# A change to a kernel

A Trainium2 kernel in raw Bass for eight cores. Each change is traced through the code before it is run; then its result is given, and at the end why.

## The inputs

From the reference program:

~~~python
kernel_name = 'mk_seq_preln_d2_jaxref_1024_8afe0c'
~~~

The reference program's inputs, by name, type and shape, before any split over the cores:

~~~text
L0_attn_x: float32 [8, 2048, 1024]
L0_attn_W_DQ: float32 [512, 64]
L0_attn_W_UQ: float32 [64, 512]
L0_attn_W_DKV: float32 [1024, 64]
L0_attn_W_UKV: float32 [128, 1024]
L0_attn_W_QR: float32 [64, 64]
L0_attn_W_KR: float32 [64, 64]
L0_attn_W_O: float32 [64, 64]
L0_attn_q_norm_w: float32 [64]
L0_attn_k_norm_w: float32 [64]
L0_ffn_weight: float32 [1024, 1024]
L1_attn_W_dq: float32 [256, 1024]
L1_attn_W_uq: float32 [1024, 256]
L1_attn_W_dkv: float32 [256, 1024]
L1_attn_W_uk: float32 [1024, 256]
L1_attn_W_uv: float32 [1024, 256]
L1_attn_W_o: float32 [1024, 1024]
L1_ffn_W1: float32 [1024, 4096]
L1_ffn_b1: float32 [4096]
L1_ffn_quantum_phases: float32 [4096]
L1_ffn_quantum_weights_real: float32 [4096]
L1_ffn_quantum_weights_imag: float32 [4096]
L1_ffn_W2: float32 [4096, 1024]
L1_ffn_b2: float32 [1024]
~~~

## The kernel

This version passes the check below. Parts that the changes do not touch are left out, as marked.

~~~python
import math
import numpy as np
import concourse.bass as bass
import concourse.mybir as mybir
from concourse.bass_utils import run_bass_kernel_spmd
F32 = mybir.dt.float32
BF16 = mybir.dt.bfloat16
AF = mybir.ActivationFunctionType
OP = mybir.AluOpType
AX = mybir.AxisListType
T = 2048
D = 1024
NCH = 8
NQ = 4
QW = 512
NKC = 16
HD = 64
RMS_EPS = 1.1920929e-07
LN_EPS = 1e-5
DFF = 4096
# ... lines 21 to 26 stand in the diff
SBANK = (0, 1, 4, 5)
PBANK = (2, 3, 7)
class Sig:
    def __init__(self, nc, name, counted, known):
        self.sem = nc.semaphore(name).__enter__()
# ... lines 32 to 37 stand in the diff
        self.n += 16
        self.counted[(self.name, *step)] = self.n
        return self.sem, 16
    def at(self, *step):
        return self.sem, self.known[(self.name, *step)] if self.known else 1
def blocks():
    return [(h, qq, kc) for h in range(16) for qq in range(NQ) for kc in range(4 * qq + 4)]
BLK = blocks()
# ... lines 46 to 51 left out
class Kernel:
    def __init__(self, known):
        self.nc = bass.Bass("TRN2", target_bir_lowering=False)
        self.counted = {}
# ... lines 56 to 58 left out
    def sig(self, name):
        return Sig(self.nc, name, self.counted, self.known)
    def declare_dram(self):
        self.dr = {}
        for name, shape, dt in (
# ... lines 64 to 69 left out
                ("wuv1", [D, 256], F32), ("wo1T", [D, D], F32), ("w1p", [DFF, D], F32),
                ("w2", [DFF, D], F32), ("b1", [32, 128], F32), ("th1", [32, 128], F32),
                ("qwr", [32, 128], F32), ("qwi", [32, 128], F32), ("b2", [8, 128], F32),
                ("ident", [128, 128], F32), ("mask", [128, 4 * QW], BF16),
                ("identb", [128, 128], BF16), ("all1", [128, 128], F32),
                ("one1", [1, 128], F32), ("ones2b", [128, 2], F32), ("onesb2", [2, 128], F32)):
            self.dr[name] = self.nc.dram_tensor(name, shape, dt, kind="ExternalInput").ap()
        self.y_out = self.nc.dram_tensor("y_out", [T, D], F32, kind="ExternalOutput").ap()
    def sb(self, name, shape, dt=F32):
        return self.nc.alloc_sbuf_tensor(name, list(shape), dt)
    def ov(self, name, shape, dt, off):
# ... lines 81 to 87 stand in the diff
        self.I128 = self.sb("I128", [128, 128])
        self.ALL1 = self.sb("ALL1", [128, 128])
        self.ONES2B = self.sb("ONES2B", [128, 2])
        self.ONESB2 = self.sb("ONESB2", [2, 128])
        self.ONE1 = self.sb("ONE1", [1, 128])
        self.SM = self.sb("SM", [128, 64])
        self.ROWS = self.sb("ROWS", [2, QW])
        self.SC = [self.sb(f"SC_{i}", [128, QW]) for i in range(4)]
        self.RBF = self.sb("RBF", [128, QW])
        self.TMPE = self.sb("TMPE", [128, QW])
        self.I128B = self.sb("I128B", [128, 128], BF16)
        self.VEC = self.sb("VECL", [128, 192])
        self.TR32 = self.sb("TR32", [32, 128])
        self.base = self.nc.sbuf_top - 104 * K
        self.PS = [self.nc.alloc_psum_tensor(f"PS{i}", [128, QW], F32) for i in range(8)]
# ... lines 103 to 145 left out
        self.CKV = [self.ov(f"CKV{i}", [128, T], F32, i * 8 * K) for i in range(2)]
        self.UU = [self.ov(f"UU{i}", [128, T], F32, 16 * K + i * 8 * K) for i in range(2)]
        self.WA = [self.ov(f"L1W{i}", [128, T], F32, 48 * K + i * 8 * K) for i in range(2)]
        self.WUQT = self.ov("WUQT", [128, T], F32, 94 * K)
        self.QP = self.ov("QP", [128, T], F32, 48 * K)
        self.KHD = self.ov("KHD", [128, T], F32, 56 * K)
        self.VFA1 = self.ov("VFA1", [128, T], F32, 64 * K)
        self.VFB1 = self.ov("VFB1", [128, T], F32, 72 * K)
        self.XNH = self.ov("XNH", [128, 8 * QW], BF16, 0)
# ... lines 155 to 165 stand in the diff
        self.const_ld = self.sig("const_ld")
        self.w0a_ld = self.sig("w0a_ld")
        self.diag_ld = self.sig("diag_ld")
        self.wpa_ld, self.wpb_ld = self.sig("wpa_ld"), self.sig("wpb_ld")
        self.wtr_ld = [self.sig(f"wtr_ld{i}") for i in range(2)]
# ... lines 171 to 179 stand in the diff
        for i in range(16):
            e.dma_start(out=self.TM[i][:], in_=self.dr["x_in"][128 * i:128 * (i + 1), :]).then_inc(*self.x_ld[i].up16("x"))
        e.dma_start(out=self.I128[:, :], in_=self.dr["ident"][:, :]).then_inc(*self.ident_ld.up16("i"))
        for nm, dst in (("mask", self.MSK), ("all1", self.ALL1), ("one1", self.ONE1), ("ones2b", self.ONES2B),
                        ("onesb2", self.ONESB2), ("identb", self.I128B)):
            e.dma_start(out=dst[:, :], in_=self.dr[nm][:, :]).then_inc(*self.const_ld.up16("all"))
    def pe_entry(self, e):
        e.wait_ge(*self.ident_ld.at("i"))
        for c in range(NCH):
            for g in range(4):
# ... lines 190 to 192 left out
                for j in range(4):
                    tt = 4 * g + j
                    if c == 0:
                        e.wait_ge(*self.x_ld[tt].at("x"))
# ... lines 197 to 199 left out
    def dve_entry(self, e):
        for c in range(NCH):
            for g in range(4):
                n = 4 * c + g
                e.wait_ge(*self.pe.at("xT", n))
                e.tensor_copy(self.X[c][:, QW * g:QW * (g + 1)], self.PS[g % 2][:]).then_inc(*self.dve.up("x", n))
    def pe_ln(self, e, ln, qq):
        cols = slice(QW * qq, QW * (qq + 1))
        if qq:
            e.wait_ge(*self.act.at("ln_m2", ln, qq - 1))
        for c in range(NCH):
            e.matmul(self.PS[4][:], self.ALL1[:], self.X[c][:, cols], start=(c == 0), stop=(c == 7)).then_inc(*self.pe.up("ln_s", ln, qq, c))
            e.wait_ge(*self.act.at("ln_sq", ln, qq, c))
            e.matmul(self.PS[5][:], self.ALL1[:], self.SC[c % 2][:], start=(c == 0), stop=(c == 7)).then_inc(*self.pe.up("ln_q", ln, qq, c))
    def act_ln(self, e, ln, qq):
        cols = slice(QW * qq, QW * (qq + 1))
        for c in range(NCH):
# ... lines 217 to 220 left out
            e.activation(self.SC[c % 2][:], self.X[c][:, cols], AF.Square).then_inc(*self.act.up("ln_sq", ln, qq, c))
        e.wait_ge(*self.pe.at("ln_q", ln, qq, 7))
        e.activation(self.MU[:, cols], self.PS[4][:], AF.Identity, scale=1.0 / D).then_inc(*self.act.up("mu", ln, qq))
        if qq:
            e.wait_ge(*self.act.at("rb", ln, qq - 1))
        e.activation(self.SC[2][:], self.PS[5][:], AF.Identity, scale=1.0 / D).then_inc(*self.act.up("ln_m2", ln, qq))
        e.wait_ge(*self.act.at("mu", ln, qq))
        e.activation(self.SC[3][:], self.MU[:, cols], AF.Square).then_inc(*self.act.up("ln_mu2", ln, qq))
# ... lines 229 to 231 left out
        e.activation(self.RBC[:, cols], self.SC[3][:], AF.Exp, scale=-0.5).then_inc(*self.act.up("rb", ln, qq))
    def dve_ln(self, e, ln, qq):
        e.wait_ge(*self.act.at("ln_mu2", ln, qq))
        e.tensor_tensor(self.SC[2][:], self.SC[2][:], self.SC[3][:], OP.subtract).then_inc(*self.dve.up("ln_sub", ln, qq))
        e.wait_ge(*self.dve.at("ln_sub", ln, qq))
        e.tensor_single_scalar(self.SC[2][:], self.SC[2][:], LN_EPS, OP.add).then_inc(*self.dve.up("ln_var", ln, qq))
    def pe_head(self, e, L, h, kt, qt, vt, rows):
        half = h % 2
        hs_ctx, hs_z = (HI, LO) if half else (LO, HI)
        for qq in range(NQ):
# ... lines 242 to 244 left out
            for kc in range(kcmax + 2):
                if kc < kcmax:
# ... lines 247 to 255 left out
                    mm.then_inc(*self.pe.up("S", L, n))
# ... lines 257 to 268 left out
    def pe_ctx(self, e, L, w):
# ... lines 270 to 273 left out
        e.matmul(self.PS[6][hs_ctx, :], self.I128[hs_z, hs_z], self.RBF[hs_z, :], start=True, stop=True).then_inc(*self.pe.up("rzT", L, w))
    def act_head(self, e, L, h, col):
# ... lines 276 to 279 left out
        for qq in range(NQ):
            kcmax = 4 * qq + 4
            w = 4 * h + qq
            for kc in range(kcmax):
# ... lines 284 to 286 left out
                e.wait_ge(*self.pe.at("S", L, n))
                e.activation(self.E32[kc % 3][:], self.PS[SBANK[n % 4]][:], AF.Exp, bias=negc).then_inc(*self.act.up("exp", L, n))
# ... lines 289 to 291 left out
            e.activation(self.TMPE[hs_z, :], self.PS[PBANK[w % 3]][hs_z, :], AF.Ln).then_inc(*self.act.up("lnz", L, w))
            e.wait_ge(*self.act.at("lnz", L, w))
            e.activation(self.RBF[hs_z, :], self.TMPE[hs_z, :], AF.Exp, scale=-1.0).then_inc(*self.act.up("rz", L, w))
# ... lines 295 to 300 left out
    def dve_ctx(self, e, L, w):
        h, qq = w // 4, w % 4
# ... lines 303 to 305 left out
        e.tensor_copy(self.RBF[hs, :], self.PS[6][hs, :]).then_inc(*self.dve.up("rzc", L, w))
        e.wait_ge(*self.dve.at("rzc", L, w))
        e.tensor_tensor(self.TMPE[hs, :], self.PS[PBANK[w % 3]][hs, :], self.RBF[hs, :], OP.mult).then_inc(*self.dve.up("ctx", L, w))
        e.wait_ge(*self.dve.at("ctx", L, w))
        e.tensor_tensor(x, x, self.TMPE[hs, :], OP.add).then_inc(*self.dve.up("xadd", L, w))
    def dve_bound(self, e, L, h, qt, kt, col):
        e.tensor_reduce(self.SC[0][:, 0:1], qt[:, 0:T], AX.X, OP.max, apply_absolute_value=True).then_inc(*self.dve.up("bq", L, h))
        e.tensor_reduce(self.SC[0][:, 1:2], kt[:, 0:T], AX.X, OP.max, apply_absolute_value=True).then_inc(*self.dve.up("bk", L, h))
        e.wait_ge(*self.act.at("bnorm", L, h))
        e.tensor_tensor(self.SC[0][:, 6:7], self.SC[0][:, 4:5], self.SC[0][:, 5:6], OP.mult).then_inc(*self.dve.up("bprod", L, h))
        e.wait_ge(*self.dve.at("bprod", L, h))
        e.tensor_scalar(self.SM[:, col:col + 1], self.SC[0][:, 6:7], 43.0, -1.0, OP.min, OP.mult).then_inc(*self.dve.up("negc", L, h))
# ... lines 318 to 325 left out
    def sp_l0a(self, e):
        for nm, dst, cols in (("wdq", self.W_DQ, 64), ("wuqT", self.W_UQ, 64), ("wdkv", self.W_DKV, 64), ("wukvT", self.W_UKV, 128)):
            for ch in range(self.dr[nm].shape[0] // 128):
                e.dma_start(out=dst[:, cols * ch:cols * (ch + 1)], in_=self.dr[nm][128 * ch:128 * (ch + 1), :]).then_inc(*self.w0a_ld.up16("all"))
        for hs in (LO, HI):
            for nm, dst in (("wqrT", self.W_QR), ("wkrT", self.W_KR), ("woT", self.W_O)):
                e.dma_start(out=dst[hs, :], in_=self.dr[nm][:, :]).then_inc(*self.w0a_ld.up16("all"))
            for nm, col in (("qnw", 0), ("knw", 1)):
                e.dma_start(out=self.SM[hs, col:col + 1], in_=self.dr[nm][0:1, :]).then_inc(*self.w0a_ld.up16("all"))
        e.wait_ge(*self.dve.at("diag"))
        for tn, c0 in ((self.EQT, 0), (self.EKT, 64), (self.WOE2, 128)):
            e.dma_start(out=tn[64:128, 64:128], in_=self.STG[:, c0:c0 + 64]).then_inc(*self.diag_ld.up16("all"))
# ... lines 338 to 360 left out
        for tn, c0 in ((self.EQT, 0), (self.EKT, 64), (self.WOE2, 128)):
# ... lines 362 to 459 left out
    def dve_l0a(self, e, c):
        if c:
            e.wait_ge(*self.pe.at("PV", 0, 80 * c - 1))
        for i in range(11):
# ... lines 464 to 473 left out
                    e.tensor_copy(self.VFB[:, 128 * kc + 64:128 * (kc + 1)], self.PS[2 + kc % 2][:, 64:128]).then_inc(*self.dve.up("V", c, kc))
# ... lines 475 to 480 left out
            if 2 <= i <= 9:
# ... lines 482 to 484 left out
                rb = self.RSBP[k % 2]
# ... lines 486 to 573 left out
        for tt in range(16):
# ... lines 575 to 588 left out
        for qq in range(NQ):
# ... lines 590 to 614 left out
            e.tensor_copy(self.AT[m][:], self.PS[2][0:128, 0:256]).then_inc(*self.dve.up("at", m))
# ... lines 616 to 650 left out
        for tt in range(16):
# ... lines 652 to 675 left out
        for qq in range(NQ):
# ... lines 677 to 709 left out
    def pool_l0f(self, e):
        e.wait_ge(*self.pe.at("vef", 1, 1))
        e.wait_ge(*self.act.at("rb", 1, 3))
        for tt in range(16):
            cols = slice(128 * tt, 128 * (tt + 1))
            for ci in range(4):
# ... lines 716 to 719 left out
                e.wait_ge(*self.pool.at("xs", tt, ci))
                e.tensor_tensor(d, d, self.RBC[:, cols], OP.mult).then_inc(*self.pool.up("xt", 1, tt, ci))
        for qq in range(NQ):
            cols = slice(QW * qq, QW * (qq + 1))
            e.wait_ge(*self.dve.at("rab", qq))
            for cp in range(0, NCH, 2):
# ... lines 726 to 731 left out
                for j in range(2):
                    d = self.XN[:, QW * j:QW * (j + 1)]
                    e.tensor_tensor(d, self.X[cp + j][:, cols], self.MU[:, cols], OP.subtract).then_inc(*self.pool.up("qs", qq, cp, j))
                    e.wait_ge(*self.pool.at("qs", qq, cp, j))
                    e.tensor_tensor(d, d, self.RBC[:, cols], OP.mult).then_inc(*self.pool.up("qn", qq, cp, j))
# ... lines 737 to 741 left out
            for m in range(NCH):
                e.wait_ge(*self.dve.at("ff0", qq, m))
                e.tensor_tensor(self.X[m][:, cols], self.X[m][:, cols], self.SC[2 + m % 2][:], OP.add).then_inc(*self.pool.up("ff0", qq, m))
    def act_l0f(self, e):
        e.wait_ge(*self.dve.at("sm30"))
        for qq in range(NQ):
            for cp in range(0, NCH, 2):
# ... lines 749 to 753 left out
                e.activation(self.U[:], self.XN[:], AF.Identity, bias=self.SM[:, 30:31], scale=1.0).then_inc(*self.act.up("u", qq, cp))
                e.wait_ge(*self.act.at("u", qq, cp))
                e.activation(self.R[:], self.U[:], AF.Copy).then_inc(*self.act.up("r", qq, cp))
    def sp_l1a(self, e):
        e.wait_ge(*self.act.at("rb", 2, 3))
        e.wait_ge(*self.pool.at("ff0", 3, 7))
        for nm, dst in (("wdq1T", self.WA[0]), ("wdkv1T", self.WA[1])):
            for ch in range(8):
                e.dma_start(out=dst[:, 256 * ch:256 * (ch + 1)], in_=self.dr[nm][128 * ch:128 * (ch + 1), :]).then_inc(*self.w1a_ld.up16("down"))
        for ch in range(2):
            e.dma_start(out=self.WUQT[:, 1024 * ch:1024 * (ch + 1)], in_=self.dr["wuq1T"][128 * ch:128 * (ch + 1), :]).then_inc(*self.w1b_ld.up16("up"))
        for k, (nm, nch) in enumerate((("b1", 32), ("b2", 8), ("qwr", 32), ("th1", 32), ("qwi", 32))):
            if k:
                e.wait_ge(*self.pe.at("vecT", k - 1))
            e.dma_start(out=self.TR32[0:nch, :], in_=self.dr[nm][0:nch, :]).then_inc(*self.tr_ld.up16(k))
    def pe_l1a_down(self, e):
        e.wait_ge(*self.w1a_ld.at("down"))
        for qq in range(NQ):
# ... lines 772 to 779 left out
    def dve_l1a_down(self, e):
        for qq in range(NQ):
            cols = slice(QW * qq, QW * (qq + 1))
            for c in range(NCH):
# ... lines 784 to 787 left out
                e.tensor_tensor(self.SC[0][:], self.X[c][:, cols], self.MU[:, cols], OP.subtract).then_inc(*self.dve.up("xs1", qq, c))
                e.wait_ge(*self.dve.at("xs1", qq, c))
                e.tensor_tensor(self.SC[0][:], self.SC[0][:], self.RBC[:, cols], OP.mult).then_inc(*self.dve.up("xn1", qq, c))
# ... lines 791 to 802 left out
    def pe_l1a(self, e, c):
# ... lines 804 to 808 left out
        if c == 2:
            for k, (c0, nch) in enumerate(((64, 32), (96, 8), (104, 32), (0, 32), (32, 32))):
# ... lines 811 to 813 left out
                e.transpose(self.PS[7][0:128, 0:nch], self.TR32[0:nch, :], self.I128[0:nch, 0:nch]).then_inc(*self.pe.up("vecT", k))
        for qq in range(NQ):
# ... lines 816 to 818 left out
        for qq in range(NQ):
# ... lines 820 to 823 left out
        for kc in range(NKC):
# ... lines 825 to 840 left out
        for qq in range(NQ):
            e.wait_ge(*self.pe.at("q1", c, qq))
            e.tensor_copy(self.QP[:, QW * qq:QW * (qq + 1)], self.PS[2 + qq][:]).then_inc(*self.dve.up("q1", c, qq))
        for qq in range(NQ):
            e.wait_ge(*self.pe.at("k1", c, qq))
            e.tensor_copy(self.KHD[:, QW * qq:QW * (qq + 1)], self.PS[2 + qq][:]).then_inc(*self.dve.up("k1", c, qq))
        for kc in range(NKC):
# ... lines 848 to 862 left out
    def dve_l1f_prologue(self, e):
        V, S = self.VEC, self.SC[1]
        for k, (c0, nch) in enumerate(((64, 32), (96, 8), (104, 32), (0, 32), (32, 32))):
            e.wait_ge(*self.pe.at("vecT", k))
            e.tensor_copy(V[:, c0:c0 + nch], self.PS[7][0:128, 0:nch]).then_inc(*self.dve.up("vec", k))
        e.wait_ge(*self.dve.at("vec", 4))
        e.tensor_copy(S[:, 96:128], V[:, 0:32]).then_inc(*self.dve.up("tsin"))
        e.wait_ge(*self.dve.at("tsin"))
        e.tensor_copy(V[:, 136:168], S[:, 96:128]).then_inc(*self.dve.up("ts2"))
# ... lines 872 to 874 left out
        e.tensor_scalar(V[:, 136:168], S[:, 96:128], 1.0, PI_F / 2.0, OP.mult, OP.add).then_inc(*self.dve.up("ts3"))
        e.wait_ge(*self.dve.at("ts3"))
        self.dve_rred(e, 136, "cos")
        e.wait_ge(*self.act.at("cos"))
        e.tensor_tensor(self.SC[2][:, 32:64], self.SC[2][:, 0:32], V[:, 32:64], OP.mult)
        e.tensor_tensor(self.SC[3][:, 32:64], self.SC[3][:, 0:32], V[:, 104:136], OP.mult).then_inc(*self.dve.up("ph_a"))
        e.wait_ge(*self.dve.at("ph_a"))
        e.tensor_tensor(self.SC[2][:, 32:64], self.SC[2][:, 32:64], self.SC[3][:, 32:64], OP.add).then_inc(*self.dve.up("ph_b"))
        e.wait_ge(*self.dve.at("ph_b"))
        e.scalar_tensor_tensor(V[:, 32:64], self.SC[2][:, 32:64], 0.1, V[:, 32:64], OP.mult, OP.mult)
# ... lines 885 to 902 stand in the diff
        e.scalar_tensor_tensor(V[:, c0:c0 + 32], S[:, 64:96], -TPI_LO, V[:, c0:c0 + 32], OP.mult, OP.add).then_inc(*self.dve.up(nm, "lo"))
        e.wait_ge(*self.dve.at(nm, "lo"))
    def act_l1f_prologue(self, e):
        e.wait_ge(*self.dve.at("sin", "lo"))
        e.activation(self.SC[2][:, 0:32], self.VEC[:, 136:168], AF.Sin).then_inc(*self.act.up("sin"))
        e.wait_ge(*self.dve.at("cos", "lo"))
        e.activation(self.SC[3][:, 0:32], self.VEC[:, 136:168], AF.Sin).then_inc(*self.act.up("cos"))
# ... lines 910 to 1113 stand in the diff
        e.wait_ge(*self.dve.at("x", 31))
        for qq in range(NQ):
            self.pe_ln(e, 0, qq)
        self.pe_l0a_weights(e)
        e.wait_ge(*self.act.at("rb", 0, 3))
        for c in range(NCH):
            self.pe_l0a(e, c)
        e.wait_ge(*self.dve.at("xadd", 0, 63))
        for qq in range(NQ):
            self.pe_ln(e, 1, qq)
        e.wait_ge(*self.act.at("rb", 1, 3))
        self.pe_l0f(e)
        e.wait_ge(*self.pool.at("ff0", 3, 7))
        for qq in range(NQ):
            self.pe_ln(e, 2, qq)
        e.wait_ge(*self.act.at("rb", 2, 3))
        self.pe_l1a_down(e)
        for c in range(NCH):
            self.pe_l1a(e, c)
        e.wait_ge(*self.dve.at("xadd", 1, 63))
        for qq in range(NQ):
# ... lines 1135 to 1141 stand in the diff
            self.act_ln(e, 0, qq)
        for c in range(NCH):
            self.act_l0a(e, c)
        e.wait_ge(*self.dve.at("xadd", 0, 63))
        for qq in range(NQ):
            self.act_ln(e, 1, qq)
        self.act_l0f(e)
        e.wait_ge(*self.pool.at("ff0", 3, 7))
        for qq in range(NQ):
            self.act_ln(e, 2, qq)
        for c in range(NCH):
            self.act_l1a(e, c)
        e.wait_ge(*self.dve.at("xadd", 1, 63))
        for qq in range(NQ):
            self.act_ln(e, 3, qq)
        self.act_l1f(e)
    def run_dve(self, e):
        self.dve_entry(e)
        for qq in range(NQ):
            self.dve_ln(e, 0, qq)
        e.wait_ge(*self.act.at("rb", 0, 3))
# ... lines 1163 to 1165 left out
        for qq in range(NQ):
            self.dve_ln(e, 1, qq)
        e.wait_ge(*self.act.at("rb", 1, 3))
        self.dve_l0f(e)
        for qq in range(NQ):
            self.dve_ln(e, 2, qq)
        e.wait_ge(*self.act.at("rb", 2, 3))
        self.dve_l1a_down(e)
        for c in range(NCH):
            self.dve_l1a(e, c)
        for qq in range(NQ):
# ... lines 1177 to 1183 stand in the diff
        self.pool_l0f(e)
        self.pool_l1f(e)
    def run_sp(self, e):
        self.sp_entry(e)
        self.sp_l0a(e)
# ... lines 1189 to 1195 stand in the diff
            block.tensor(self.run_pe)
            block.vector(self.run_dve)
            block.scalar(self.run_act)
            block.gpsimd(self.run_pool)
            block.sync(self.run_sp)
        return self.nc
def build_program():
    first = Kernel({})
    first.build()
    return Kernel(first.counted).build()
# ... lines 1206 to 1265 left out
def kernel(**inputs):
    nc = _get_nc()
    in_maps = [_host_inputs(inputs, c) for c in range(8)]
    res = run_bass_kernel_spmd(nc, in_maps, core_ids=list(range(8)))
    return np.stack([r["y_out"] for r in res.results]).astype(np.float32)
~~~

## The check

Each version is built for the chip and then run in the instruction-level simulator with its race detector on. The run must end, and the outputs must be finite and agree with the reference within bounds. A version can fail by a data race, a semaphore race, a deadlock, NaN or inf, wrong values, a read of memory that it has not written, or a refusal by the build. The simulator fills memory that was never written with NaN and refuses most reads of bytes that still belong to an earlier tile.

## Change 1, to the kernel above

~~~diff
--- before.py
+++ after.py
@@ -21,6 +21,9 @@
 FCW = 128
 NFC = DFF // FCW
 PI_F = float(np.float32(math.pi))
+MAGIC = 12582912.0
+INV2PI = float(np.float32(1.0 / (2.0 * math.pi)))
+SIN_SCALE = 6.2831845
 TPI_HI = float(np.float32(2.0 * math.pi))
 TPI_LO = float(np.float32(2.0 * math.pi - float(np.float32(2.0 * math.pi))))
 LO, HI = slice(0, 64), slice(64, 128)
@@ -32,6 +35,7 @@
         self.name, self.counted, self.known, self.n = name, counted, known, 0
     def up(self, *step):
         self.n += 1
+        assert (self.name, *step) not in self.counted
         self.counted[(self.name, *step)] = self.n
         return self.sem, 1
     def up16(self, *step):
@@ -81,7 +85,8 @@
         return self.nc.alloc_sbuf_tensor_at(name, list(shape), dt, offset=self.base + off)
     def allocate(self):
         K = 1024
-        self.X = [self.sb(f"X{c}", [128, T]) for c in range(NCH)]
+        self.XA = self.sb("XA", [128, NCH, T])
+        self.X = [self.XA[:, c, :] for c in range(NCH)]
         self.MU = self.sb("MU", [128, T])
         self.RBC = self.sb("RBC", [128, T])
         self.E32 = [self.sb(f"E32_{i}", [128, QW]) for i in range(3)]
@@ -155,11 +160,12 @@
         self.XNL = self.ov("XNL", [128, 8 * QW], BF16, 8 * K)
         self.ACH = self.ov("ACH", [128, 32 * QW], BF16, 16 * K)
         self.ACL = self.ov("ACL", [128, 32 * QW], BF16, 48 * K)
-        self.W1F = [self.ov(f"W1F{i}", [128, 1024], F32, 80 * K + i * 4096) for i in range(2)]
-        self.WH = [self.ov(f"W1H{i}", [128, 1024], BF16, 88 * K + i * 4096) for i in range(2)]
-        self.WL = [self.ov(f"W1L{i}", [128, 1024], BF16, 90 * K + i * 4096) for i in range(2)]
-        self.W2F = [self.ov(f"W2F{i}", [128, 1024], F32, 96 * K + i * 4096) for i in range(2)]
-        self.XO = [self.ov(f"XO{i}", [128, 1024], F32, 40 * K + i * 4096) for i in range(2)]
+        self.WF = [self.ov(f"WF{i}", [128, 1024], F32, 80 * K + i * 4096) for i in range(3)]
+        self.WH = [self.ov(f"WH{i}", [128, 1024], BF16, 92 * K + i * 2048) for i in range(3)]
+        self.WL = [self.ov(f"WL{i}", [128, 1024], BF16, 98 * K + i * 2048) for i in range(3)]
+        self.TB = [self.E32[0], self.E32[1], self.E32[2], self.RBF]
+        self.FB = [self.TMPE, self.SC[0]]
+        self.XT = [self.SC[1], self.SC[2]]
     def signals(self):
         self.x_ld = [self.sig(f"x_ld{i}") for i in range(16)]
         self.ident_ld = self.sig("ident_ld")
@@ -171,9 +177,8 @@
         self.rowr_ld = self.sig("rowr_ld")
         self.w1a_ld, self.w1b_ld = self.sig("w1a_ld"), self.sig("w1b_ld")
         self.tr_ld = self.sig("tr_ld")
-        self.w1f_ld = [self.sig(f"w1f_ld{i}") for i in range(2)]
-        self.w2f_ld = [self.sig(f"w2f_ld{i}") for i in range(2)]
-        self.y_st = [self.sig(f"y_st{i}") for i in range(2)]
+        self.wf_ld = [self.sig(f"wf_ld{i}") for i in range(3)]
+        self.y_st = self.sig("y_st")
         self.pe, self.dve = self.sig("pe_step"), self.sig("dve_step")
         self.act, self.pool = self.sig("act_step"), self.sig("pool_step")
     def sp_entry(self, e):
@@ -885,18 +890,12 @@
         e.scalar_tensor_tensor(V[:, 0:32], V[:, 64:96], 0.1, V[:, 0:32], OP.mult, OP.add).then_inc(*self.dve.up("th"))
         e.wait_ge(*self.dve.at("th"))
         self.dve_rred(e, 0, "theta")
+        e.tensor_single_scalar(V[:, 0:32], V[:, 0:32], INV2PI, OP.mult).then_inc(*self.dve.up("turns"))
     def dve_rred(self, e, c0, nm):
         V, S = self.VEC, self.SC[1]
-        e.tensor_scalar(S[:, 0:32], V[:, c0:c0 + 32], 1.0 / (2 * math.pi), 8.5, OP.mult, OP.add).then_inc(*self.dve.up(nm, "t"))
+        e.tensor_single_scalar(S[:, 0:32], V[:, c0:c0 + 32], INV2PI, OP.mult).then_inc(*self.dve.up(nm, "t"))
         e.wait_ge(*self.dve.at(nm, "t"))
-        e.tensor_copy(S[:, 32:64], S[:, 0:32]).then_inc(*self.dve.up(nm, "c"))
-        e.wait_ge(*self.dve.at(nm, "c"))
-        for k in (8.0, 4.0, 2.0, 1.0):
-            e.tensor_scalar(S[:, 64:96], S[:, 32:64], k, k, OP.is_ge, OP.mult).then_inc(*self.dve.up(nm, "b", k))
-            e.wait_ge(*self.dve.at(nm, "b", k))
-            e.tensor_tensor(S[:, 32:64], S[:, 32:64], S[:, 64:96], OP.subtract).then_inc(*self.dve.up(nm, "s", k))
-            e.wait_ge(*self.dve.at(nm, "s", k))
-        e.scalar_tensor_tensor(S[:, 64:96], S[:, 0:32], -8.0, S[:, 32:64], OP.add, OP.subtract).then_inc(*self.dve.up(nm, "n"))
+        e.tensor_scalar(S[:, 64:96], S[:, 0:32], MAGIC, MAGIC, OP.add, OP.subtract).then_inc(*self.dve.up(nm, "n"))
         e.wait_ge(*self.dve.at(nm, "n"))
         e.scalar_tensor_tensor(V[:, c0:c0 + 32], S[:, 64:96], -TPI_HI, V[:, c0:c0 + 32], OP.mult, OP.add).then_inc(*self.dve.up(nm, "hi"))
         e.wait_ge(*self.dve.at(nm, "hi"))
@@ -910,204 +909,238 @@
     def sp_l1f(self, e):
         e.wait_ge(*self.pe.at("v1", 7, 15))
         e.wait_ge(*self.pe.at("PV", 1, 639))
+        for g in range(64 * NQ):
+            qq, stage, i = g // 64, g // 32 % 2, g % 32
+            if g >= 3:
+                e.wait_ge(*self.dve.at("wl", g - 3))
+            src = self.dr["w2" if stage else "w1p"]
+            e.dma_start(out=self.WF[g % 3][:], in_=src[128 * i:128 * (i + 1), :]).then_inc(*self.wf_ld[g % 3].up16(g))
+            if qq and g % 64 in (16, 22, 28, 34):
+                self.sp_y(e, 4 * (qq - 1) + (g % 64 - 16) // 6)
+        for tt in range(12, 16):
+            self.sp_y(e, tt)
+        e.wait_ge(*self.y_st.at(15))
+    def sp_y(self, e, tt):
+        e.wait_ge(*self.act.at("yT", tt))
+        e.wait_ge(*self.dve.at("yT", tt))
+        e.dma_start(out=self.y_out[128 * tt:128 * (tt + 1), :].rearrange("p (c j) -> p c j", c=NCH),
+                    in_=self.XA[:, :, 128 * tt:128 * (tt + 1)]).then_inc(*self.y_st.up16(tt))
+    def act_wh(self, e, g):
+        if g < 64 * NQ:
+            e.wait_ge(*self.wf_ld[g % 3].at(g))
+            if g >= 3:
+                e.wait_ge(*self.pe.at("tile", g - 3))
+            e.activation(self.WH[g % 3][:], self.WF[g % 3][:], AF.Copy).then_inc(*self.act.up("wh", g))
+    def dve_wl(self, e, g):
+        if g < 64 * NQ:
+            e.wait_ge(*self.act.at("wh", g))
+            e.tensor_tensor(self.WL[g % 3][:], self.WF[g % 3][:], self.WH[g % 3][:], OP.subtract).then_inc(*self.dve.up("wl", g))
+    def act_turns(self, e, qq, fc):
+        n = NFC * qq + fc
+        e.wait_ge(*self.pe.at("tile", 64 * qq + fc))
+        if n >= 4:
+            e.wait_ge(*self.pool.at("acl", n - 4))
+        e.activation(self.TB[n % 4][:], self.PS[fc % 4][:], AF.Identity, bias=self.VEC[:, fc:fc + 1],
+                     scale=0.1 * INV2PI).then_inc(*self.act.up("turns", n))
+    def act_sine(self, e, n):
+        e.wait_ge(*self.dve.at("frac", n))
+        e.activation(self.TB[n % 4][:], self.FB[n % 2][:], AF.Sin, scale=SIN_SCALE).then_inc(*self.act.up("sine", n))
+    def act_ach(self, e, n):
+        qq, fc = n // NFC, n % NFC
+        e.wait_ge(*self.dve.at("a", n))
+        if qq and fc == 0:
+            e.wait_ge(*self.pe.at("tile", 64 * qq - 1))
+        e.activation(self.ACH[:, QW * fc:QW * (fc + 1)], self.TB[n % 4][:], AF.Copy).then_inc(*self.act.up("ach", n))
+    def act_xnh(self, e, qq, c):
+        e.wait_ge(*(self.pool.at("xnb", qq, c) if qq or c % 2 else self.dve.at("xnb", qq, c)))
+        if qq:
+            e.wait_ge(*self.pe.at("tile", 64 * qq - 33))
+        e.activation(self.XNH[:, QW * c:QW * (c + 1)], self.XT[c % 2][:], AF.Copy).then_inc(*self.act.up("xnh", qq, c))
+    def y_bank(self, tt):
+        return 2 * (tt % 2) + (0 if tt >= 12 else 4)
+    def act_y(self, e, tt):
+        e.wait_ge(*self.pe.at("yT", tt))
+        e.activation(self.XA[:, 0:4, 128 * tt:128 * (tt + 1)], self.PS[self.y_bank(tt)][:].rearrange("p (c j) -> p c j", c=4),
+                     AF.Copy).then_inc(*self.act.up("yT", tt))
+    def dve_y(self, e, tt):
+        e.wait_ge(*self.pe.at("yT", tt))
+        e.tensor_copy(self.XA[:, 4:8, 128 * tt:128 * (tt + 1)],
+                      self.PS[self.y_bank(tt) + 1][:].rearrange("p (c j) -> p c j", c=4)).then_inc(*self.dve.up("yT", tt))
+    def act_l1f(self, e):
+        for g in range(2):
+            self.act_wh(e, g)
+        for c in range(NCH):
+            self.act_xnh(e, 0, c)
+        for g in range(64 * NQ):
+            qq, stage, i = g // 64, g // 32 % 2, g % 32
+            n = NFC * qq + i
+            if stage == 0:
+                if i:
+                    self.act_turns(e, qq, i - 1)
+                self.act_wh(e, g + 2)
+                if i > 1:
+                    self.act_ach(e, n - 2)
+                if i:
+                    self.act_sine(e, n - 1)
+                if qq and i in (12, 18, 24, 30):
+                    self.act_y(e, 4 * (qq - 1) + (i - 12) // 6)
+            else:
+                if i == 0:
+                    self.act_turns(e, qq, 31)
+                self.act_wh(e, g + 2)
+                if i == 0:
+                    self.act_ach(e, n + 30)
+                    self.act_sine(e, n + 31)
+                if i == 1:
+                    self.act_ach(e, n + 30)
+                if qq + 1 < NQ and 3 <= i < 11:
+                    self.act_xnh(e, qq + 1, i - 3)
+        for tt in range(12, 16):
+            self.act_y(e, tt)
+    def dve_frac(self, e, n):
+        e.wait_ge(*self.act.at("turns", n))
+        if n >= 2:
+            e.wait_ge(*self.act.at("sine", n - 2))
+        e.tensor_scalar(self.FB[n % 2][:], self.TB[n % 4][:], MAGIC, MAGIC, OP.add, OP.subtract).then_inc(*self.dve.up("whole", n))
+        e.wait_ge(*self.dve.at("whole", n))
+        e.tensor_tensor(self.FB[n % 2][:], self.TB[n % 4][:], self.FB[n % 2][:], OP.subtract).then_inc(*self.dve.up("frac", n))
+    def dve_a(self, e, n):
+        fc = n % NFC
+        t = self.TB[n % 4]
+        e.wait_ge(*self.act.at("sine", n))
+        e.scalar_tensor_tensor(t[:], t[:], self.VEC[:, 32 + fc:33 + fc], self.PS[fc % 4][:], OP.mult, OP.add).then_inc(*self.dve.up("q", n))
+        e.wait_ge(*self.dve.at("q", n))
+        e.tensor_scalar(t[:], t[:], self.VEC[:, 64 + fc:65 + fc], 0.0, OP.add, OP.max).then_inc(*self.dve.up("a", n))
+    def dve_l1f(self, e):
+        for g in range(2):
+            self.dve_wl(e, g)
+        for c in range(0, NCH, 2):
+            self.xn_first(e, self.dve, c)
+        for g in range(64 * NQ):
+            qq, stage, i = g // 64, g // 32 % 2, g % 32
+            n = NFC * qq + i
+            if stage == 0:
+                if i:
+                    self.dve_frac(e, n - 1)
+                self.dve_wl(e, g + 2)
+                if i:
+                    self.dve_a(e, n - 1)
+                if qq and i in (12, 18, 24, 30):
+                    self.dve_y(e, 4 * (qq - 1) + (i - 12) // 6)
+            else:
+                if i == 0:
+                    self.dve_frac(e, n + 31)
+                self.dve_wl(e, g + 2)
+                if i == 0:
+                    self.dve_a(e, n + 31)
+                if i == 31:
+                    for m in range(NCH):
+                        x = self.X[m][:, QW * qq:QW * (qq + 1)]
+                        e.wait_ge(*self.pe.at("h2m", qq, m))
+                        e.scalar_tensor_tensor(x, self.PS[m][:], self.VEC[:, 96 + m:97 + m], x, OP.add, OP.add).then_inc(*self.dve.up("res", qq, m))
+        for tt in range(12, 16):
+            self.dve_y(e, tt)
+    def xn_first(self, e, own, c):
+        self.xn(e, own, 0, c)
+    def xn(self, e, own, qq, c):
+        cols = slice(QW * qq, QW * (qq + 1))
+        t = self.XT[c % 2]
+        if c >= 2:
+            e.wait_ge(*own.at("xnl", qq, c - 2))
+        elif qq == 1:
+            e.wait_ge(*self.dve.at("xnl", 0, 6))
+        e.tensor_tensor(t[:], self.X[c][:, cols], self.MU[:, cols], OP.subtract).then_inc(*own.up("xna", qq, c))
+        e.wait_ge(*own.at("xna", qq, c))
+        e.tensor_tensor(t[:], t[:], self.RBC[:, cols], OP.mult).then_inc(*own.up("xnb", qq, c))
+        e.wait_ge(*own.at("xnb", qq, c))
+        e.wait_ge(*self.act.at("xnh", qq, c))
+        e.tensor_tensor(self.XNL[:, QW * c:QW * (c + 1)], t[:], self.XNH[:, QW * c:QW * (c + 1)], OP.subtract).then_inc(*own.up("xnl", qq, c))
+    def pool_l1f(self, e):
+        e.wait_ge(*self.act.at("rb", 3, 3))
+        for c in range(1, NCH, 2):
+            self.xn_first(e, self.pool, c)
         for qq in range(NQ):
             for fc in range(NFC):
                 n = NFC * qq + fc
-                if fc >= 2:
-                    e.wait_ge(*self.dve.at("w1l", n - 2))
-                elif qq:
-                    e.wait_ge(*self.dve.at("w1l", n - 2))
-                e.dma_start(out=self.W1F[fc % 2][:], in_=self.dr["w1p"][128 * fc:128 * (fc + 1), :]).then_inc(*self.w1f_ld[fc % 2].up16(n))
-            for kc in range(NFC):
-                n = NFC * qq + kc
-                if kc >= 2:
-                    e.wait_ge(*self.dve.at("w2l", n - 2))
-                else:
-                    if qq:
-                        e.wait_ge(*self.dve.at("w2l", n - 2))
-                e.dma_start(out=self.W2F[kc % 2][:], in_=self.dr["w2"][128 * kc:128 * (kc + 1), :]).then_inc(*self.w2f_ld[kc % 2].up16(n))
-    def act_wsplit(self, e, which, n):
-        i = n % 2
-        if which == 1:
-            e.wait_ge(*self.w1f_ld[i].at(n))
-            if n >= 2:
-                e.wait_ge(*(self.pe.at("h1", n - 2) if n % NFC >= 2 else self.pe.at("h2", n - 2)))
-            e.activation(self.WH[i][:], self.W1F[i][:], AF.Copy).then_inc(*self.act.up("w1h", n))
-        else:
-            e.wait_ge(*self.w2f_ld[i].at(n))
-            e.wait_ge(*(self.pe.at("h2", n - 2) if n % NFC >= 2 else self.pe.at("h1", n - n % NFC + 30 + n % NFC)))
-            e.activation(self.WH[i][:], self.W2F[i][:], AF.Copy).then_inc(*self.act.up("w2h", n))
-    def dve_wsplit(self, e, which, n):
-        i = n % 2
-        if which == 1:
-            e.wait_ge(*self.act.at("w1h", n))
-            e.tensor_tensor(self.WL[i][:], self.W1F[i][:], self.WH[i][:], OP.subtract).then_inc(*self.dve.up("w1l", n))
-        else:
-            e.wait_ge(*self.act.at("w2h", n))
-            e.tensor_tensor(self.WL[i][:], self.W2F[i][:], self.WH[i][:], OP.subtract).then_inc(*self.dve.up("w2l", n))
-    def act_l1f(self, e):
+                e.wait_ge(*self.act.at("ach", n))
+                e.tensor_tensor(self.ACL[:, QW * fc:QW * (fc + 1)], self.TB[n % 4][:], self.ACH[:, QW * fc:QW * (fc + 1)], OP.subtract).then_inc(*self.pool.up("acl", n))
+            if qq + 1 < NQ:
+                for c in range(NCH):
+                    self.xn(e, self.pool, qq + 1, c)
+    def pe_l1f(self, e):
         for qq in range(NQ):
             for fc in range(NFC):
-                n = NFC * qq + fc
-                if fc + 1 < NFC:
-                    self.act_wsplit(e, 1, n + 1)
-                if fc == NFC - 2:
-                    self.act_wsplit(e, 2, NFC * qq)
-                bank = self.PS[fc % 4]
-                e.wait_ge(*self.pe.at("h1", n))
-                if n:
-                    e.wait_ge(*self.act.at("relu", n - 1))
-                e.activation(self.SC[0][:], bank[:], AF.Identity, bias=self.VEC[:, fc:fc + 1], scale=0.1).then_inc(*self.act.up("arg", n))
-                e.activation(self.SC[1][:], bank[:], AF.Identity, bias=self.VEC[:, 64 + fc:65 + fc], scale=1.0).then_inc(*self.act.up("hid", n))
-                e.wait_ge(*self.pool.at("wrap", n))
-                e.activation(self.SC[2][:], self.SC[0][:], AF.Sin).then_inc(*self.act.up("sine", n))
-                e.wait_ge(*self.dve.at("q", n))
-                if fc == 0 and qq:
-                    e.wait_ge(*self.pe.at("h2", NFC * qq - 1))
-                e.activation(self.ACH[:, QW * fc:QW * (fc + 1)], self.SC[0][:], AF.Relu)
-                e.activation(self.SC[3][:], self.SC[0][:], AF.Relu).then_inc(*self.act.up("relu", n))
-            for kc in range(NFC):
-                n = NFC * qq + kc
-                if kc + 1 < NFC:
-                    self.act_wsplit(e, 2, n + 1)
-                if qq + 1 < NQ and kc == 30:
-                    self.act_wsplit(e, 1, NFC * (qq + 1))
-    def dve_l1f(self, e):
-        e.wait_ge(*self.w1f_ld[0].at(0))
-        e.tensor_copy(self.WH[0][:], self.W1F[0][:]).then_inc(*self.dve.up("w1h0"))
-        e.wait_ge(*self.dve.at("w1h0"))
-        e.tensor_tensor(self.WL[0][:], self.W1F[0][:], self.WH[0][:], OP.subtract).then_inc(*self.dve.up("w1l", 0))
-        for qq in range(NQ):
-            cols = slice(QW * qq, QW * (qq + 1))
-            if qq == 0:
-                for c in range(NCH):
-                    self.dve_xn(e, 0, c)
-            for fc in range(NFC):
-                n = NFC * qq + fc
-                if fc + 1 < NFC:
-                    self.dve_wsplit(e, 1, n + 1)
-                if fc == NFC - 2:
-                    self.dve_wsplit(e, 2, NFC * qq)
-                if n:
-                    e.wait_ge(*self.pool.at("acl", n - 1))
-                e.wait_ge(*self.act.at("arg", n))
-                e.tensor_scalar(self.SC[2][:], self.SC[0][:], PI_F, TPI_HI, OP.is_ge, OP.mult).then_inc(*self.dve.up("ge", n))
-                e.tensor_scalar(self.SC[3][:], self.SC[0][:], -PI_F, TPI_HI, OP.is_le, OP.mult).then_inc(*self.dve.up("le", n))
-                e.wait_ge(*self.dve.at("le", n))
-                e.tensor_tensor(self.SC[0][:], self.SC[0][:], self.SC[2][:], OP.subtract).then_inc(*self.dve.up("wrap", n))
-                e.wait_ge(*self.act.at("sine", n))
-                e.scalar_tensor_tensor(self.SC[0][:], self.SC[2][:], self.VEC[:, 32 + fc:33 + fc], self.SC[1][:], OP.mult, OP.add).then_inc(*self.dve.up("q", n))
-            for kc in range(NFC):
-                n = NFC * qq + kc
-                if kc + 1 < NFC:
-                    self.dve_wsplit(e, 2, n + 1)
-                if kc < NCH and qq + 1 < NQ:
-                    self.dve_xn(e, qq + 1, kc)
-                if qq + 1 < NQ and kc == 30:
-                    self.dve_wsplit(e, 1, NFC * (qq + 1))
-            for m in range(NCH):
-                e.wait_ge(*self.pe.at("h2m", qq, m))
-                e.scalar_tensor_tensor(self.X[m][:, cols], self.PS[m][:], 0.0, self.X[m][:, cols], OP.add, OP.add).then_inc(*self.dve.up("res", qq, m))
-        e.wait_ge(*self.dve.at("res", 3, 7))
-        for m in range(NCH):
-            for qq in range(NQ):
-                cols = slice(QW * qq, QW * (qq + 1))
-                e.tensor_scalar_add(self.X[m][:, cols], self.X[m][:, cols], self.VEC[:, 96 + m:97 + m]).then_inc(*self.dve.up("y", m, qq))
-    def dve_xn(self, e, qq, c):
-        cols = slice(QW * qq, QW * (qq + 1))
-        if qq:
-            e.wait_ge(*self.pe.at("h1", NFC * qq - 1))
-            if c == 0:
-                e.wait_ge(*self.act.at("relu", NFC * qq - 1))
-                e.wait_ge(*self.dve.at("q", NFC * qq - 1))
-        if c:
-            e.wait_ge(*self.dve.at("xnl", qq, c - 1))
-        e.tensor_tensor(self.SC[0][:], self.X[c][:, cols], self.MU[:, cols], OP.subtract).then_inc(*self.dve.up("xs2", qq, c))
-        e.wait_ge(*self.dve.at("xs2", qq, c))
-        e.tensor_tensor(self.SC[0][:], self.SC[0][:], self.RBC[:, cols], OP.mult).then_inc(*self.dve.up("xn2", qq, c))
-        e.wait_ge(*self.dve.at("xn2", qq, c))
-        e.tensor_copy(self.XNH[:, QW * c:QW * (c + 1)], self.SC[0][:]).then_inc(*self.dve.up("xnh", qq, c))
-        e.wait_ge(*self.dve.at("xnh", qq, c))
-        e.tensor_tensor(self.XNL[:, QW * c:QW * (c + 1)], self.SC[0][:], self.XNH[:, QW * c:QW * (c + 1)], OP.subtract).then_inc(*self.dve.up("xnl", qq, c))
-    def pool_l1f(self, e):
-        for qq in range(NQ):
-            for fc in range(NFC):
-                n = NFC * qq + fc
-                e.wait_ge(*self.dve.at("wrap", n))
-                e.tensor_tensor(self.SC[0][:], self.SC[0][:], self.SC[3][:], OP.add).then_inc(*self.pool.up("wrap", n))
-                e.wait_ge(*self.act.at("relu", n))
-                e.tensor_tensor(self.ACL[:, QW * fc:QW * (fc + 1)], self.SC[3][:], self.ACH[:, QW * fc:QW * (fc + 1)], OP.subtract).then_inc(*self.pool.up("acl", n))
-    def pe_l1f(self, e):
-        for qq in range(NQ):
-            for fc in range(NFC):
-                n = NFC * qq + fc
-                bank = self.PS[fc % 4]
-                if fc >= 4:
-                    e.wait_ge(*self.act.at("hid", n - 4))
-                elif qq:
-                    e.wait_ge(*self.dve.at("res", qq - 1, fc))
-                for kc in range(8):
-                    for pi in range(3):
-                        if kc == 0:
-                            if pi == 0:
-                                e.wait_ge(*(self.act.at("w1h", n) if n else self.dve.at("w1h0")))
-                            if pi == 2:
-                                e.wait_ge(*self.dve.at("w1l", n))
-                        if fc == 0 and pi < 2:
-                            e.wait_ge(*self.dve.at("xnl" if pi else "xnh", qq, kc))
-                        w = (self.WH, self.WH, self.WL)[pi][n % 2]
-                        a = (self.XNH, self.XNL, self.XNH)[pi]
-                        mm = e.matmul(bank[:], w[:, FCW * kc:FCW * (kc + 1)], a[:, QW * kc:QW * (kc + 1)],
-                                      start=(kc == 0 and pi == 0), stop=(kc == 7 and pi == 2))
-                mm.then_inc(*self.pe.up("h1", n))
-            for kc in range(NFC):
-                n = NFC * qq + kc
-                for m in range(NCH):
-                    for pi in range(3):
-                        if m == 0:
-                            if pi == 0:
-                                e.wait_ge(*self.act.at("w2h", n))
-                                e.wait_ge(*self.act.at("relu", n))
-                            if pi == 1:
-                                e.wait_ge(*self.pool.at("acl", n))
-                            if pi == 2:
-                                e.wait_ge(*self.dve.at("w2l", n))
-                        if kc == 0 and m < 4 and pi == 0:
-                            e.wait_ge(*self.act.at("hid", NFC * qq + 28 + m))
-                        if kc == 0 and m >= 4 and pi == 0 and qq:
-                            e.wait_ge(*self.dve.at("res", qq - 1, m))
-                        w = (self.WH, self.WH, self.WL)[pi][n % 2]
-                        a = (self.ACH, self.ACL, self.ACH)[pi]
-                        mm = e.matmul(self.PS[m][:], w[:, 128 * m:128 * (m + 1)], a[:, QW * kc:QW * (kc + 1)],
-                                      start=(kc == 0 and pi == 0), stop=(kc == 31 and pi == 2))
-                    if kc == 31:
-                        mm.then_inc(*self.pe.up("h2m", qq, m))
-                if kc < 31:
-                    mm.then_inc(*self.pe.up("h2", n))
-                else:
-                    self.pe.counted[("pe_step", "h2", n)] = self.pe.n
-    def pe_exit(self, e):
-        for tt in range(16):
-            for c in range(NCH):
-                if tt == 0:
-                    e.wait_ge(*self.dve.at("res", 3, c))
-                else:
-                    e.wait_ge(*self.dve.at("yT", tt - 1, c))
-                e.wait_ge(*self.dve.at("y", c, tt // 4))
-                e.transpose(self.PS[c][:, 0:128], self.X[c][:, 128 * tt:128 * (tt + 1)], self.I128[:]).then_inc(*self.pe.up("yT", tt, c))
-    def dve_exit(self, e):
-        for tt in range(16):
-            if tt >= 2:
-                e.wait_ge(*self.y_st[tt % 2].at(tt - 2))
-            for c in range(NCH):
-                e.wait_ge(*self.pe.at("yT", tt, c))
-                e.tensor_copy(self.XO[tt % 2][:, 128 * c:128 * (c + 1)], self.PS[c][:, 0:128]).then_inc(*self.dve.up("yT", tt, c))
-    def sp_exit(self, e):
-        for tt in range(16):
-            e.wait_ge(*self.dve.at("yT", tt, 7))
-            e.dma_start(out=self.y_out[128 * tt:128 * (tt + 1), :], in_=self.XO[tt % 2][:]).then_inc(*self.y_st[tt % 2].up16(tt))
-        for i in range(2):
-            e.wait_ge(*self.y_st[i].at(14 + i))
+                self.pe_up(e, qq, fc)
+                if qq and fc in (11, 17, 23, 29):
+                    self.pe_y(e, 4 * (qq - 1) + (fc - 11) // 6)
+            for kc in range(2):
+                self.pe_down(e, qq, kc, range(4, 8))
+            for kc in range(2):
+                self.pe_down(e, qq, kc, range(4))
+            for kc in range(2, NFC):
+                self.pe_down(e, qq, kc, range(8))
+        for tt in range(12, 16):
+            self.pe_y(e, tt)
+    def pe_up(self, e, qq, fc):
+        g, n = 64 * qq + fc, NFC * qq + fc
+        bank = self.PS[fc % 4]
+        if fc >= 4:
+            e.wait_ge(*self.dve.at("q", n - 4))
+        elif qq:
+            e.wait_ge(*self.dve.at("res", qq - 1, fc))
+        for kc in range(8):
+            for pi in range(3):
+                if kc == 0 and pi == 0:
+                    e.wait_ge(*self.act.at("wh", g))
+                if kc == 0 and pi == 2:
+                    e.wait_ge(*self.dve.at("wl", g))
+                if fc == 0 and pi == 0:
+                    e.wait_ge(*self.act.at("xnh", qq, kc))
+                if fc == 0 and pi == 1:
+                    e.wait_ge(*(self.pool if qq or kc % 2 else self.dve).at("xnl", qq, kc))
+                w = (self.WH, self.WH, self.WL)[pi][g % 3]
+                a = (self.XNH, self.XNL, self.XNH)[pi]
+                mm = e.matmul(bank[:], w[:, FCW * kc:FCW * (kc + 1)], a[:, QW * kc:QW * (kc + 1)],
+                              start=(kc == 0 and pi == 0), stop=(kc == 7 and pi == 2))
+        mm.then_inc(*self.pe.up("tile", g))
+    def pe_down(self, e, qq, kc, ms):
+        g, n = 64 * qq + 32 + kc, NFC * qq + kc
+        for m in ms:
+            for pi in range(3):
+                if m == ms[0] and pi == 0:
+                    e.wait_ge(*self.act.at("wh", g))
+                    e.wait_ge(*self.act.at("ach", n))
+                if m == ms[0] and pi == 1:
+                    e.wait_ge(*self.pool.at("acl", n))
+                if m == ms[0] and pi == 2:
+                    e.wait_ge(*self.dve.at("wl", g))
+                if kc == 0 and pi == 0:
+                    if m < 4:
+                        e.wait_ge(*self.dve.at("q", NFC * qq + 28 + m))
+                    elif qq:
+                        e.wait_ge(*self.act.at("yT", 4 * qq - 1))
+                        e.wait_ge(*self.dve.at("yT", 4 * qq - 1))
+                w = (self.WH, self.WH, self.WL)[pi][g % 3]
+                a = (self.ACH, self.ACL, self.ACH)[pi]
+                mm = e.matmul(self.PS[m][:], w[:, 128 * m:128 * (m + 1)], a[:, QW * kc:QW * (kc + 1)],
+                              start=(kc == 0 and pi == 0), stop=(kc == 31 and pi == 2))
+            if kc == 31:
+                mm.then_inc(*self.pe.up("h2m", qq, m))
+                if m == 7:
+                    self.pe.counted[("pe_step", "tile", g)] = self.pe.n
+            elif m == (7 if kc >= 2 else 3):
+                mm.then_inc(*self.pe.up("tile", g))
+    def pe_y(self, e, tt):
+        for c in range(NCH):
+            if tt % 4 == 0:
+                e.wait_ge(*self.dve.at("res", tt // 4, c))
+            if tt >= 2 and c == 0:
+                e.wait_ge(*self.act.at("yT", tt - 2))
+            if tt >= 2 and c == 4:
+                e.wait_ge(*self.dve.at("yT", tt - 2))
+            mm = e.transpose(self.PS[self.y_bank(tt) + c // 4][:, 128 * (c % 4):128 * (c % 4 + 1)],
+                             self.X[c][:, 128 * tt:128 * (tt + 1)], self.I128[:])
+        mm.then_inc(*self.pe.up("yT", tt))
     def run_pe(self, e):
         self.pe_entry(e)
         e.wait_ge(*self.const_ld.at("all"))
@@ -1135,7 +1168,6 @@
             self.pe_ln(e, 3, qq)
         e.wait_ge(*self.act.at("rb", 3, 3))
         self.pe_l1f(e)
-        self.pe_exit(e)
     def run_act(self, e):
         e.wait_ge(*self.dve.at("x", 31))
         for qq in range(NQ):
@@ -1177,7 +1209,6 @@
             self.dve_ln(e, 3, qq)
         e.wait_ge(*self.act.at("rb", 3, 3))
         self.dve_l1f(e)
-        self.dve_exit(e)
     def run_pool(self, e):
         for c in range(NCH):
             self.pool_l0a(e, c)
@@ -1189,7 +1220,6 @@
         self.sp_l0f(e)
         self.sp_l1a(e)
         self.sp_l1f(e)
-        self.sp_exit(e)
     def build(self):
         self.signals()
         with self.nc.Block() as block:
~~~

### Trace

1. The diff, hunk by hunk.
 - Constants `MAGIC`, `INV2PI`, `SIN_SCALE`.
 - `Sig.up` asserts that a step name is new.
 - Eight `X{c}` tensors become views of one `XA` [128, 8, 2048].
 - Overlays: `WF` 3 slots at 80K, `WH` at 92K, `WL` at 98K. `XO` goes. `TB`, `FB`, `XT` alias `E32`, `RBF`, `TMPE`, `SC[0..2]`.
 - Signals: three `wf_ld`, one `y_st`.
 - Prologue: `dve_rred` rounds with `MAGIC`, and theta is scaled to turns.
 - Layer-1 feed-forward is rewritten on all five engines: one tile index g of 0..255, up tiles in banks 0–3, down tiles in banks 0–7, and output transposes in banks 4–7 or, for tt ≥ 12, banks 0–3.
 - The exit functions and their calls go.

2. Space. `XA` holds 8·2048·4 = 65536 bytes, equal to eight 8 KiB tensors. `WF` is 3·4096, 80K–92K; `WH` is 3·2048, 92K–98K; `WL` is 98K–104K, which ends exactly at the 104K overlay. `ACL` ends at 80K. Nothing overlaps within the phase. The first `WF` load waits for `("v1", 7, 15)` and `("PV", 1, 639)`, so the earlier overlay tenants that PE reads are finished; part of the overlay table is left out.

3. The new assert: could a second `up` repeat a key? `counted` is a fresh dict per Kernel, so the second build does not clash with the first. The printed names carry indices; `act "turns", n` and `dve "turns"` differ in semaphore name. `tile` is raised once per g: for kc 0 and 1 only at m=3 of the second half, for kc 2..30 at m=7, and for kc=31 it is set directly to the `h2m` 7 count. Names in left-out lines cannot be examined.

4. Prologue. `(t + MAGIC) - MAGIC` rounds to an integer; the VectorE page of the Trainium skill gives FP32 internal compute, which this needs. The scaled theta follows the wait on `"lo"`. Its reader, the bias in `act_turns`, comes after ACT's wait for DVE's `xadd 1,63`, a later count if the prologue sits in `dve_l1a`; the printed `run_dve` has no prologue call after that. Turns are 0.1·INV2PI·h + theta·INV2PI, and theta already contains 0.1·b1. Fraction ±0.5 times 6.2831845 is 3.14159225, inside π. Then `a = max(h + qw·sine + b1, 0)`, the old arithmetic.

5. Weights. SP g=3 waits `wl(0)`; `wl(0)` waits `wh(0)`, so both readers of slot 0 are done. `act_wh(3)` waits `tile(0)`, covering `WH`; `dve_wl(3)` follows `wh(3)`, covering `WL`. Each slot has only one load in flight, so each `wf_ld` wait has a single meaning. Last g=255 uses slot 0 and is produced in iteration 253.

6. First normalisation. DVE takes c=0,2,4,6 in SC[1], Pool c=1,3,5,7 in SC[2]. Both have waited for `rb 3,3`, after which PE and ACT are done with these scratch tiles. ACT runs xnh 0..7 in order; c=2 needs DVE `xnl 0,0`, which needs xnh 0: no cycle. For qq=1, c=0 Pool waits DVE `xnl 0,6`, the last reader of SC[1]. For c=1 its own waits on `xnb(1,0)` pass only after the earlier Pool counts. At qq ≥ 2 the prior `xnl` reaches Pool through PE, `tile`, ACT and `ach`. XNH overwrite waits tile 64qq−33: for qq=1 that is tile 31, the last up tile. XNL follows `xnh`.

7. TB and FB. n=4 reuses TB[0]; `turns(4)` waits `acl(0)`, which waits `ach(0)`, which waits `a(0)`. `whole(n)` waits `sine(n-2)`, the last reader of FB[n%2]. Sine overwrites TB only after `frac`. Pool touches no PSUM.

8. Up banks. Does PE overwrite bank fc%4 too early? fc=4 waits `q(0)`; q waits sine, after `turns`, so both readers are done and DVE and ACT do not meet in the bank. At qq=1, fc=0..3 wait `res(0, fc)`.

9. The stage boundary for a deadlock. At g=32 PE starts kc 0 and 1 on banks 4–7, needing `wh(32)`, `wh(33)`, made in ACT iterations 30 and 31. ACT iteration 32 does `turns(31)` (tile 31), `wh(34)` (tile 31), `ach(30)`, `sine(31)`. DVE does `frac(31)`, `wl(34)`, `a(31)`. None needs tile 32. PE then gets q 28..31 for banks 0–3 and raises tile 32, which releases `wh(35)`; `ach(31)` follows, needed by PE only at kc=31. The wait chain closes. In iteration 63, `wh(65)` waits tile 62, made by kc=30, before `h2m`.

10. Output banks. Suspicion: for tt=0, c=0 waits only `res(0,0)` yet writes bank 4, which DVE reads for `res(0,4)`. PE has already passed up tile fc=11 of qq=1, whose `q(n-4)` is q(39), later on DVE than `res(0,7)`. Closed. tt=2 reuses banks 4 and 5 after both `yT(0)` waits, the DVE one at c=4 before the first write of bank 5. Down kc=0, m ≥ 4 waits both `yT(4qq-1)`.
 For tt=12, c=0..3 write bank 0 after `res(3,0)`; bank 1 begins at c=4 after `res(3,4)`. tt=13 writes banks 2 and 3 after `res(3,7)` was awaited. tt=14 waits `yT(12)`.

11. The in-place output. `act_y` and `dve_y` overwrite X columns of tt only after all eight transposes raise `pe yT`. Those columns belong to qq−1, already normalised and summed; Pool reads only qq+1 columns. Column c·128+j lands at XA[:, c, 128tt+j], matching the DMA rearrangement. Strided views of different tt name disjoint bytes. ACT reads the even bank and DVE the odd one.

12. SP stores. tt=0 goes out after `WF(80)` is issued; `act_y(0)` is in iteration 76, which needs only `wh(78)`. tt=3 goes at g%64=34, with `yT` in iteration i=30 needing wh 32. No cycle. `y_st` receives 16·16 = 256 and is waited for only at 256, so no partial count is trusted. `res` of qq waits `h2m`, after every xn(qq) read.

13. Transposes and matmul groups. The PSUM page of the Trainium skill says that `first_mm` clears the bits of the whole bank. Each group owns its bank, and no transpose enters a bank holding an open group: during up tiles they use 4–7, at the end 0–3.

14. Weighing. No fault was found. The riskiest new access is the transpose into bank 4 while DVE's residual reads could linger; `e.wait_ge(*self.dve.at("q", n - 4))` at fc=11 closes it. What remains is a duplicate step name in left-out code. The forecast is a pass.

Verdict before the run: it passes the check (chance of passing: 84 in 100).

### Result

The version passed the check. It also gave the right result on a Trainium2 chip.

## Why change 1 passed

A near version failed with a data race:

~~~text
PsumBankConflict: PSUM bank conflict (core 0): DVE READ(PS4) and the earlier PE WRITE(PS4) both use PSUM bank 4, partitions 0-31, and nothing orders them: the earlier instruction is PE instruction #11295 and engine DVE is only synchronized with PE instructions through #11283.
Prior Instruction I-16729 :  PE Matmult out=[dt.float32@PS4_set+256:[[512, 128], [1, 128]]] in=[dt.float32@I128_set:[[128, 128], [1, 128]], dt.float32@XA_set+5632:[[16384, 128], [1, 128]]] start_tensor_calc=True stop_tensor_calc=True is_transpose=True tile_size=(128, 128) tile_position=(0, 0) 
[cut]
~~~

From that version to this one:

~~~diff
--- before.py
+++ after.py
@@ -957,12 +957,14 @@
             e.wait_ge(*self.pe.at("tile", 64 * qq - 33))
         e.activation(self.XNH[:, QW * c:QW * (c + 1)], self.XT[c % 2][:], AF.Copy).then_inc(*self.act.up("xnh", qq, c))
+    def y_bank(self, tt):
+        return 2 * (tt % 2) + (0 if tt >= 12 else 4)
     def act_y(self, e, tt):
         e.wait_ge(*self.pe.at("yT", tt))
-        e.activation(self.XA[:, 0:4, 128 * tt:128 * (tt + 1)], self.PS[4 + 2 * (tt % 2)][:].rearrange("p (c j) -> p c j", c=4),
+        e.activation(self.XA[:, 0:4, 128 * tt:128 * (tt + 1)], self.PS[self.y_bank(tt)][:].rearrange("p (c j) -> p c j", c=4),
                      AF.Copy).then_inc(*self.act.up("yT", tt))
     def dve_y(self, e, tt):
         e.wait_ge(*self.pe.at("yT", tt))
         e.tensor_copy(self.XA[:, 4:8, 128 * tt:128 * (tt + 1)],
-                      self.PS[5 + 2 * (tt % 2)][:].rearrange("p (c j) -> p c j", c=4)).then_inc(*self.dve.up("yT", tt))
+                      self.PS[self.y_bank(tt) + 1][:].rearrange("p (c j) -> p c j", c=4)).then_inc(*self.dve.up("yT", tt))
     def act_l1f(self, e):
         for g in range(2):
@@ -1137,5 +1139,5 @@
             if tt >= 2 and c == 4:
                 e.wait_ge(*self.dve.at("yT", tt - 2))
-            mm = e.transpose(self.PS[4 + 2 * (tt % 2) + c // 4][:, 128 * (c % 4):128 * (c % 4 + 1)],
+            mm = e.transpose(self.PS[self.y_bank(tt) + c // 4][:, 128 * (c % 4):128 * (c % 4 + 1)],
                              self.X[c][:, 128 * tt:128 * (tt + 1)], self.I128[:])
         mm.then_inc(*self.pe.up("yT", tt))
~~~

It could most easily have broken at the last residual. For `qq` 3, DVE's `res` reads `self.PS[m]` for `m` 0 to 7 in turn, while `pe_y` for `tt` 12 waits `res(3, c)` one `c` at a time. A transpose for `c` 0 to 3 therefore knows only that banks 0 to `c` have been read.

`return 2 * (tt % 2) + (0 if tt >= 12 else 4)` puts those four in bank 0, already freed by `res(3, 0)`. Bank 1 begins at `c` 4, after `res(3, 4)`, and `tt` 13 takes banks 2 and 3 after `res(3, 7)`.

The near version used `4 + 2 * (tt % 2) + c // 4`, so bank 4. Its message fits exactly: `PS4_set+256` is column block 2, and `XA_set+5632` is 2·2048 + 128·12, hence `c` 2, `tt` 12. That write waited `res(3, 2)`; the DVE read of `PS4` is `res(3, 4)`, by elimination: the message prints no DVE instruction, but after `res(3, 2)` the only other PSUM reads on DVE are banks 3 and 5 to 7. The gap from #11283 to #11295 is 12, which fits the nine matmuls that follow `h2m(3, 4)` and the first three transposes. The deciding rule is the message's bank-ordering check. The PSUM page also calls such an overlap a hardware error; no chip run of the near version is shown.

For `tt` 0 to 11 banks 4 to 7 are safe: `q(n - 4)` at `fc` 11, q(39) for `qq` 1, is counted after `res(0, 7)`.

The trace in hindsight. Step 10 decided it: it finds both the `tt` 0 case closed by q(39) and the `tt` 12 case closed by banks 0 to 3.

Step 12 is false in "which needs only wh(78)": iteration 76 also waits `tile` 75 in `act_turns`, `a` 42 in `act_ach`, `frac` 43 in `act_sine` and PE's `yT` 0. None depends on the store, so its conclusion stands.

Step 14 names the `tt` 0 transpose as riskiest; the near version's run shows `tt` 12 as the place that broke.

Steps 2, 3 and 4 rested partly on left-out lines: overlay tenants, step names, the prologue's call site. The build settles the duplicate-name doubt; the passing run supports the other two.

Step 3 is also too wide in "The printed names carry indices": the DVE steps `tsin`, `th` and `turns` and the ACT steps `sin` and `cos` carry none. They are safe because each is raised only once, which the build's assert confirms.

To carry over. When transposes reuse PSUM banks straight after a residual loop, check that each write's wait covers the last read of the bank it writes, not merely of the operand column it reads, and check the tail iterations apart from the interleaved ones.
